# A change to a kernel

A Trainium2 kernel in Tile. Each change is traced through the code before it is run; then its result is given, and at the end why.

## The reference

~~~python
import numpy as np
import jax
import jax.numpy as jnp
def _softmax(x, axis=-1):
    return jax.nn.softmax(x, axis=axis)
def _gelu(x):
    return jax.nn.gelu(x, approximate=True)
def _silu(x):
    return jax.nn.silu(x)
def _sigmoid(x):
    return jax.nn.sigmoid(x)
def _layernorm(x, axis=-1, eps=1e-05):
    m = jnp.mean(x, axis=axis, keepdims=True)
    v = jnp.var(x, axis=axis, keepdims=True)
    return (x - m) / jnp.sqrt(v + eps)
def _scatter_add(tgt, idx, src, axis=0):
    return tgt.at[idx].add(src)
def _segment_sum(src, seg, n):
    return jax.ops.segment_sum(src, seg, n)
kernel_name = 'mk_macaron_d1_jaxref_r8_a52be8'
def setup_inputs(seed: int=0):
    np.random.seed(seed)
    _w = jnp.asarray
    def _L0_attn_setup():
        import jax, jax.numpy as jnp
        import numpy as np
        E = 256
        H = 3
        key = jax.random.key(seed)
        ks = jax.random.split(key, 6)
        B, N = (4, 256)
        x = jax.random.normal(ks[0], (B, N, E), dtype=jnp.float32)
        Wq = jax.random.normal(ks[1], (H, E, E), dtype=jnp.float32) * 0.02
        Wk = jax.random.normal(ks[2], (H, E, E), dtype=jnp.float32) * 0.02
        Wv = jax.random.normal(ks[3], (H, E, E), dtype=jnp.float32) * 0.02
        fc_w = jax.random.normal(ks[4], (E, E), dtype=jnp.float32) * 0.02
        fc_b = jax.random.normal(ks[5], (E,), dtype=jnp.float32) * 0.02
        return {'x': x, 'Wq': Wq, 'Wk': Wk, 'Wv': Wv, 'fc_w': fc_w, 'fc_b': fc_b}
    _L0_attn_in = _L0_attn_setup()
    def _L0_ffn_setup():
        import jax, jax.numpy as jnp
        import numpy as np
        B, S, H = (1, 128, 256)
        F = 128
        E = 16
        K = 2
        NS = 1
        ROUTE_SCALE = 1.0
        key = jax.random.key(seed)
        ks = jax.random.split(key, 8)
        def w(k, shape, fan_in):
            return jax.random.normal(k, shape, jnp.float32) * fan_in ** (-0.5)
        return {'hidden_states': jax.random.normal(ks[0], (B, S, H), jnp.float32), 'gate_w': w(ks[1], (H, E), H), 'expert_bias': jnp.zeros((E,), jnp.float32), 'shared_gate_w': w(ks[2], (H, F * NS), H), 'shared_up_w': w(ks[3], (H, F * NS), H), 'shared_down_w': w(ks[4], (F * NS, H), F * NS), 'experts_gate_up': w(ks[5], (E, H, 2 * F), H), 'experts_down': w(ks[6], (E, F, H), F)}
    _L0_ffn_in = _L0_ffn_setup()
    _d = {'L0_attn_x': _L0_attn_in['x'], 'L0_attn_Wq': _L0_attn_in['Wq'], 'L0_attn_Wk': _L0_attn_in['Wk'], 'L0_attn_Wv': _L0_attn_in['Wv'], 'L0_attn_fc_w': _L0_attn_in['fc_w'], 'L0_attn_fc_b': _L0_attn_in['fc_b'], 'L0_ffn_gate_w': _L0_ffn_in['gate_w'], 'L0_ffn_expert_bias': _L0_ffn_in['expert_bias'], 'L0_ffn_shared_gate_w': _L0_ffn_in['shared_gate_w'], 'L0_ffn_shared_up_w': _L0_ffn_in['shared_up_w'], 'L0_ffn_shared_down_w': _L0_ffn_in['shared_down_w'], 'L0_ffn_experts_gate_up': _L0_ffn_in['experts_gate_up'], 'L0_ffn_experts_down': _L0_ffn_in['experts_down']}
    _x0 = _d['L0_attn_x']
    _d['L0_attn_x'] = jax.random.normal(jax.random.fold_in(jax.random.key(seed), 1), (4, 512, 256), dtype=_x0.dtype)
    del _x0
    return _d
def reference(L0_attn_x, L0_attn_Wq, L0_attn_Wk, L0_attn_Wv, L0_attn_fc_w, L0_attn_fc_b, L0_ffn_gate_w, L0_ffn_expert_bias, L0_ffn_shared_gate_w, L0_ffn_shared_up_w, L0_ffn_shared_down_w, L0_ffn_experts_gate_up, L0_ffn_experts_down):
    def _L0_attn_ref(x, Wq, Wk, Wv, fc_w, fc_b):
        import jax, jax.numpy as jnp
        import numpy as np
        E = 256
        H = 3
        Q = jnp.einsum('bne,hde->hbnd', x, Wq)
        K = jnp.einsum('bne,hde->hbnd', x, Wk)
        V = jnp.einsum('bne,hde->hbnd', x, Wv)
        scale = 1.0 / jnp.sqrt(jnp.float32(E))
        scores = jnp.einsum('hbnd,hbmd->hbnm', Q, K) * scale
        w = jax.nn.softmax(scores, axis=2)
        attn = jnp.einsum('hbnm,hbmd->hbnd', w, V)
        mean = jnp.mean(attn, axis=0)
        return mean @ fc_w.T + fc_b
    def _L0_ffn_ref(hidden_states, gate_w, expert_bias, shared_gate_w, shared_up_w, shared_down_w, experts_gate_up, experts_down):
        import jax, jax.numpy as jnp
        import numpy as np
        B, S, H = (1, 128, 256)
        F = 128
        E = 16
        K = 2
        NS = 1
        ROUTE_SCALE = 1.0
        b, s, h = hidden_states.shape
        x = hidden_states.reshape(-1, h)
        T = x.shape[0]
        router_logits = (x @ gate_w).astype(jnp.float32)
        scores = jax.nn.sigmoid(router_logits)
        _, selected = jax.lax.top_k(scores + expert_bias[None, :], K)
        top_scores = jnp.take_along_axis(scores, selected, axis=1)
        top_scores = top_scores / (top_scores.sum(-1, keepdims=True) + 1e-20)
        top_scores = top_scores * ROUTE_SCALE
        shared = jax.nn.silu(x @ shared_gate_w) * (x @ shared_up_w) @ shared_down_w
        comb = jnp.zeros((T, E), jnp.float32).at[jnp.arange(T)[:, None], selected].add(top_scores)
        routed = jnp.zeros_like(x)
        for e in range(E):
            gu = x @ experts_gate_up[e]
            g, u = jnp.split(gu, 2, axis=-1)
            routed = routed + comb[:, e:e + 1] * (jax.nn.silu(g) * u @ experts_down[e])
        return (shared + routed).reshape(b, s, h)
    x = L0_attn_x
    x = x + 0.5 * _L0_ffn_ref(_layernorm(x, axis=-1), L0_ffn_gate_w, L0_ffn_expert_bias, L0_ffn_shared_gate_w, L0_ffn_shared_up_w, L0_ffn_shared_down_w, L0_ffn_experts_gate_up, L0_ffn_experts_down)
    x = x + _L0_attn_ref(_layernorm(x, axis=-1), L0_attn_Wq, L0_attn_Wk, L0_attn_Wv, L0_attn_fc_w, L0_attn_fc_b)
    x = x + 0.5 * _L0_ffn_ref(_layernorm(x, axis=-1), L0_ffn_gate_w, L0_ffn_expert_bias, L0_ffn_shared_gate_w, L0_ffn_shared_up_w, L0_ffn_shared_down_w, L0_ffn_experts_gate_up, L0_ffn_experts_down)
    return x
_drawn_inputs = setup_inputs
def setup_inputs(seed=0):
    import zlib
    import numpy as np
    out = dict(_drawn_inputs(seed))
    spreads = {'L0_ffn_expert_bias': (0.0, 0.1)}
    factors = {'L0_attn_Wq': 8.0,
     'L0_attn_Wk': 8.0,
     'L0_attn_Wv': 6.719,
     'L0_attn_fc_w': 7.094,
     'L0_attn_fc_b': 4.942}
    for name, (base, spread) in spreads.items():
        noise = np.random.default_rng([zlib.crc32(name.encode()), seed]).standard_normal(out[name].shape)
        drawn = base * np.exp(spread * noise) if base else spread * noise
        out[name] = jnp.asarray(drawn.astype(out[name].dtype))
    for name, factor in factors.items():
        out[name] = (out[name] * factor).astype(out[name].dtype)
    return out
~~~

## The kernel

This version passes the check below.

~~~python
from contextlib import ExitStack
import concourse.bass as bass
import concourse.tile as tile
from concourse import mybir
from concourse._compat import with_exitstack
from concourse.masks import make_identity
F32 = mybir.dt.float32
BF16 = mybir.dt.bfloat16
F16 = mybir.dt.float16
I32 = mybir.dt.int32
AF = mybir.ActivationFunctionType
ALU = mybir.AluOpType
AX = mybir.AxisListType
P = 128
@with_exitstack
def tile_macaron_block(
    ctx: ExitStack,
    tc: tile.TileContext,
    x: bass.AP,
    Wq: bass.AP,
    Wk: bass.AP,
    Wv: bass.AP,
    fc_w: bass.AP,
    fc_b: bass.AP,
    gate_w: bass.AP,
    expert_bias: bass.AP,
    shared_gate_w: bass.AP,
    shared_up_w: bass.AP,
    shared_down_w: bass.AP,
    experts_gate_up: bass.AP,
    experts_down: bass.AP,
    out: bass.AP,
):
    nc = tc.nc
    B, N, H = x.shape
    NH = Wq.shape[0]
    NE = gate_w.shape[1]
    F = shared_gate_w.shape[1]
    NJ = N // P
    NC = H // P
    NT = B * NJ
    NK = 2
    NS = (NK * NT * P + NE * (P - 1)) // P
    EPS = 1e-5
    BIG = 3.0e38
    MAGIC = 12582912.0
    CEIL = 0.5 - 1.0 / (2 * P)
    assert F == P and N == 512
    const = ctx.enter_context(tc.tile_pool(name="const", bufs=1))
    weights = ctx.enter_context(tc.tile_pool(name="weights", bufs=1))
    acts = ctx.enter_context(tc.tile_pool(name="acts", bufs=1))
    small = ctx.enter_context(tc.tile_pool(name="small", bufs=4))
    route = ctx.enter_context(tc.tile_pool(name="route", bufs=1))
    work = ctx.enter_context(tc.tile_pool(name="work", bufs=2))
    att = ctx.enter_context(tc.tile_pool(name="att", bufs=2))
    dram = ctx.enter_context(tc.tile_pool(name="dram", bufs=1, space=bass.MemoryType.DRAM))
    psum = ctx.enter_context(tc.tile_pool(name="psum", bufs=3, space=bass.MemoryType.PSUM))
    xs = []
    for b in range(B):
        xb = acts.tile([P, NJ, H], F32, tag=f"x{b}", name=f"x{b}")
        nc.sync.dma_start(out=xb, in_=x[b].rearrange("(p j) h -> p j h", j=NJ))
        xs.append(xb)
    def load_rows(dram, name, eng):
        t = weights.tile([P, NC, dram.shape[1]], F32, tag=name, name=name)
        eng.dma_start(out=t, in_=dram.rearrange("(c p) f -> p c f", p=P))
        return t
    wr = load_rows(gate_w, "wr", nc.scalar)
    bias_bc = const.tile([P, NE], F32, tag="bias_bc", name="bias_bc")
    nc.scalar.dma_start(out=bias_bc, in_=expert_bias.partition_broadcast(P))
    sg = load_rows(shared_gate_w, "sg", nc.scalar)
    su = load_rows(shared_up_w, "su", nc.scalar)
    sd = weights.tile([P, H], F32, tag="sd", name="sd")
    nc.scalar.dma_start(out=sd, in_=shared_down_w)
    fcb_bc = const.tile([P, H], F32, tag="fcb_bc", name="fcb_bc")
    nc.sync.dma_start(out=fcb_bc, in_=fc_b.partition_broadcast(P))
    fcw = load_rows(fc_w, "fcw", nc.sync)
    watts = []
    for h in range(NH):
        wh = att.tile([P, 3, NC, H], F32, tag="ex", name=f"w{h}", bufs=3)
        for i, w in enumerate((Wq, Wk, Wv)):
            nc.sync.dma_start(out=wh[:, i], in_=w[h].rearrange("(c p) f -> p c f", p=P))
        watts.append([wh[:, i] for i in range(3)])
    gu = weights.tile([P, NE, NC, 2 * F], F32, tag="gu", name="gu")
    dn = weights.tile([P, NE, H], F32, tag="dn", name="dn")
    for e in range(NE):
        nc.sync.dma_start(
            out=gu[:, e], in_=experts_gate_up[e].rearrange("(c p) f -> p c f", p=P)
        )
        nc.sync.dma_start(out=dn[:, e], in_=experts_down[e])
    ident = const.tile([P, P], F32, tag="ident", name="ident")
    make_identity(nc, ident)
    eps = const.tile([P, 1], F32, tag="eps", name="eps")
    nc.gpsimd.memset(eps, EPS)
    def iota(name, pattern, base, mult, dtype=F32):
        n = 1
        for _, k in pattern:
            n *= k
        t = const.tile([P, n], dtype, tag=name, name=name)
        nc.gpsimd.iota(
            t, pattern=pattern, base=base, channel_multiplier=mult,
            allow_small_or_imprecise_dtypes=True,
        )
        return t
    rev = iota("rev", [[-1, NE]], NE, 0)
    col = iota("col", [[1, P]], 0, 0)
    cols = iota("cols", [[1, NS]], 0, 0)
    tok = iota("tok", [[P, NT]], 0, 1)
    ones = const.tile([P, P], BF16, tag="ones", name="ones")
    nc.gpsimd.memset(ones, 1.0)
    one_e = const.tile([P, NE], F32, tag="one_e", name="one_e")
    nc.gpsimd.memset(one_e, 1.0)
    row = iota("row", [[0, 1]], 0, 1)
    before = const.tile([P, P], BF16, tag="before", name="before")
    nc.vector.tensor_scalar(before, col, row[:, 0:1], None, ALU.is_gt)
    def layernorm_T(b, which, keep=None):
        n = f"{which}_{b}"
        mv = small.tile([P, NJ, 2], F32, tag="mv", name=f"mv_{n}")
        for j in range(NJ):
            st = small.tile([P, 6], F32, tag="st", name=f"st_{n}_{j}")
            nc.vector.bn_stats(out=st, in_=xs[b][:, j, :])
            nc.vector.bn_aggr(out=mv[:, j, :], in_=st)
        std = small.tile([P, NJ], F32, tag="std", name=f"std_{n}")
        nc.scalar.activation(std, mv[:, :, 1], AF.Sqrt, bias=eps)
        rstd = small.tile([P, NJ], F32, tag="rstd", name=f"rstd_{n}")
        nc.vector.reciprocal(rstd, std)
        pts = [psum.tile([P, N], F32, tag="dn", name=f"pt_{n}_{c}") for c in range(NC)]
        xn = work.tile([P, NJ, H], F32, tag="xn", name=f"xn_{n}")
        for j in range(NJ):
            nc.vector.tensor_scalar(
                xn[:, j, :], xs[b][:, j, :], mv[:, j, 0:1], rstd[:, j : j + 1],
                ALU.subtract, ALU.mult,
            )
            for c in range(NC):
                nc.tensor.transpose(
                    pts[c][:, j * P : (j + 1) * P], xn[:, j, c * P : (c + 1) * P], ident
                )
        if keep is not None:
            nc.scalar.dma_start(
                out=keep[b * N : (b + 1) * N, :].rearrange("(j p) h -> p j h", p=P), in_=xn
            )
        xnT = acts.tile([P, NC, N], F32, tag=f"xnT{b}", name=f"xnT_{n}")
        nc.scalar.copy(xnT[:, 0, :], pts[0])
        nc.vector.tensor_copy(xnT[:, 1, :], pts[1])
        return xnT
    class Ffn:
        def __init__(self, which):
            self.w = which
            self.xn_d = dram.tile([NT * P, H], F32, tag=f"xn_d_{which}", name=f"xn_d_{which}")
            self.y_d = dram.tile([NS * P, H], F32, tag=f"y_d_{which}", name=f"y_d_{which}")
            self.xnT = {}
            self.psr = psum.tile([P, 512], F32, tag="rt", name=f"psr_{which}", bufs=1)
            self.one = route.tile([P, NK, NT, NE], F32, tag="one", name=f"one_{which}")
            self.fl = route.tile([P, NK, NT], F32, tag="fl", name=f"fl_{which}")
            self.rm = route.tile([P, NK, NT], F32, tag="rm", name=f"rm_{which}")
            self.wk = route.tile([P, NK, NT], F32, tag="wk", name=f"wk_{which}")
            self.m = route.tile([P, NT, NE], BF16, tag="m", name=f"m_{which}")
            self.cum = route.tile([P, NT + 1, NE], BF16, tag="cum", name=f"cum_{which}")
            self.hot = route.tile([P, NK, NT, P], F16, tag="hot", name=f"hot_{which}")
            nc.gpsimd.memset(self.cum[:, 0, :], 0.0)
        def router(self, b):
            w = self.w
            xnT = self.xnT[b] = layernorm_T(b, f"ln{w}", self.xn_d)
            ts = slice(b * NJ, (b + 1) * NJ)
            for j in range(NJ):
                t = b * NJ + j
                for c in range(NC):
                    nc.tensor.matmul(
                        self.psr[:, t * NE : (t + 1) * NE],
                        xnT[:, c, j * P : (j + 1) * P],
                        wr[:, c, :],
                        start=(c == 0),
                        stop=(c == NC - 1),
                    )
            def t3(name):
                return small.tile([P, NJ, NE], F32, tag=name, name=f"{name}_{w}_{b}", bufs=2)
            def tk(name):
                return small.tile([P, NK, NJ], F32, tag=name, name=f"{name}_{w}_{b}", bufs=2)
            def t2(name):
                return small.tile([P, NJ], F32, tag=name, name=f"{name}_{w}_{b}", bufs=2)
            def over_e(t):
                return t.unsqueeze(2).to_broadcast([P, NJ, NE])
            def over_t(t):
                return t.unsqueeze(1).to_broadcast([P, NJ, NE])
            def over_k(t):
                return t.unsqueeze(1).to_broadcast([P, NK, NJ, NE])
            s = t3("s")
            nc.scalar.activation(
                s,
                self.psr[:, b * NJ * NE : (b + 1) * NJ * NE].rearrange("p (t e) -> p t e", e=NE),
                AF.Sigmoid,
            )
            key = t3("key")
            nc.vector.tensor_tensor(key, s, over_t(bias_bc), ALU.add)
            for k in range(NK):
                top, first = t2(f"top{k}"), t2(f"first{k}")
                eq, one = t3(f"eq{k}"), self.one[:, k, ts, :]
                nc.vector.tensor_reduce(top, key, AX.X, ALU.max)
                nc.vector.tensor_tensor(eq, key, over_e(top), ALU.is_equal)
                nc.vector.tensor_tensor(eq, eq, over_t(rev), ALU.mult)
                nc.vector.tensor_reduce(first, eq, AX.X, ALU.max)
                nc.vector.tensor_tensor(one, over_t(rev), over_e(first), ALU.is_equal)
                if k == 0:
                    nc.vector.scalar_tensor_tensor(key, one, -BIG, key, ALU.mult, ALU.add)
            m = self.m[:, ts, :]
            nc.vector.tensor_tensor(m, self.one[:, 0, ts, :], self.one[:, 1, ts, :], ALU.add)
            for j in range(NJ):
                t = b * NJ + j
                nc.vector.tensor_tensor(
                    self.cum[:, t + 1, :], self.cum[:, t, :], self.m[:, t, :], ALU.add
                )
            rank = self.psk = psum.tile([P, 512], F32, tag="rk", name=f"psk_{w}_{b}", bufs=1)
            n = NJ * NE
            nc.tensor.matmul(rank[:, 0:n], before, m, start=True, stop=False)
            nc.tensor.matmul(rank[:, 0:n], ones, self.cum[:, ts, :], start=False, stop=True)
            if b == B - 1:
                nc.tensor.matmul(rank[:, n : n + NE], ones, self.cum[:, NT, :], start=True, stop=True)
            rank3 = rank[:, 0:n].rearrange("p (t e) -> p t e", e=NE)
            rk = small.tile([P, NK, NJ, NE], F32, tag="rk", name=f"rk_{w}_{b}", bufs=2)
            nc.vector.tensor_tensor(rk, self.one[:, :, ts, :], over_k(rank3), ALU.mult)
            r = tk("r")
            nc.vector.tensor_reduce(r, rk, AX.X, ALU.add)
            fl, rm = self.fl[:, :, ts], self.rm[:, :, ts]
            a, c = tk("a"), tk("c")
            nc.vector.tensor_scalar(a, r, 1.0 / P, -CEIL, ALU.mult, ALU.add)
            nc.vector.tensor_scalar(c, a, MAGIC, None, ALU.add)
            nc.vector.tensor_scalar(fl, c, -MAGIC, None, ALU.add)
            nc.vector.scalar_tensor_tensor(rm, fl, -float(P), r, ALU.mult, ALU.add)
            for k in range(NK):
                for j in range(NJ):
                    t = b * NJ + j
                    nc.vector.tensor_scalar(
                        self.hot[:, k, t, :], col, self.rm[:, k, t : t + 1], None, ALU.is_equal
                    )
            sk4 = small.tile([P, NK, NJ, NE], F32, tag="sk4", name=f"sk4_{w}_{b}", bufs=2)
            sk, den, rec = tk("sk"), t2("den"), t2("rec")
            nc.vector.tensor_tensor(sk4, self.one[:, :, ts, :], over_k(s), ALU.mult)
            nc.vector.tensor_reduce(sk, sk4, AX.X, ALU.add)
            nc.vector.tensor_tensor(den, sk[:, 0, :], sk[:, 1, :], ALU.add)
            nc.vector.tensor_scalar(den, den, 1e-20, None, ALU.add)
            nc.vector.reciprocal(rec, den)
            nc.vector.scalar_tensor_tensor(
                self.wk[:, :, ts], sk, 0.5,
                rec.unsqueeze(1).to_broadcast([P, NK, NJ]), ALU.mult, ALU.mult,
            )
        def table(self):
            w = self.w
            def te(name, dtype=F32):
                return route.tile([P, NE], dtype, tag=name, name=f"{name}_{w}")
            n = NJ * NE
            a, c, nt, incl, off = te("na"), te("nc"), te("nt"), te("incl"), te("off")
            nc.vector.tensor_scalar(a, self.psk[:, n : n + NE], 1.0 / P, CEIL, ALU.mult, ALU.add)
            nc.vector.tensor_scalar(c, a, MAGIC, None, ALU.add)
            nc.vector.tensor_scalar(nt, c, -MAGIC, None, ALU.add)
            nc.vector.tensor_tensor_scan(incl, one_e, nt, 0.0, ALU.mult, ALU.add)
            nc.vector.tensor_tensor(off, incl, nt, ALU.subtract)
            oq4 = route.tile([P, NK * NT, NE], F32, tag="oq4", name=f"oq4_{w}")
            q = route.tile([P, NK * NT], F32, tag="q", name=f"q_{w}")
            nc.vector.tensor_tensor(
                oq4, self.one.rearrange("p k t e -> p (k t) e"),
                off.unsqueeze(1).to_broadcast([P, NK * NT, NE]), ALU.mult,
            )
            nc.vector.tensor_reduce(q, oq4, AX.X, ALU.add)
            fl = self.fl.rearrange("p k t -> p (k t)")
            nc.vector.tensor_tensor(q, q, fl, ALU.add)
            ps = psum.tile([P, NS], F32, tag="rk", name=f"pst_{w}", bufs=1)
            mine = route.tile([P, NK * NT, NS], F16, tag="mine", name=f"mine_{w}")
            for i in range(NK * NT):
                t = i % NT
                nc.vector.tensor_scalar(
                    mine[:, i, :], cols, q[:, i : i + 1], tok[:, t : t + 1],
                    ALU.is_equal, ALU.mult,
                )
                nc.tensor.matmul(
                    ps, self.hot[:, i // NT, t, :], mine[:, i, :],
                    start=(i == 0), stop=(i == NK * NT - 1),
                )
            self.src = route.tile([P, NS], I32, tag="src", name=f"src_{w}")
            nc.vector.tensor_copy(self.src, ps)
            le = route.tile([1, NS, NE], F32, tag="le", name=f"le_{w}")
            ei = route.tile([1, NS], F32, tag="ei", name=f"ei_{w}")
            nc.vector.tensor_tensor(
                le, incl[0:1, :].unsqueeze(1).to_broadcast([1, NS, NE]),
                cols[0:1, :].unsqueeze(2).to_broadcast([1, NS, NE]), ALU.is_le,
            )
            nc.vector.tensor_reduce(ei, le, AX.X, ALU.add)
            self.eidx = route.tile([1, NS], I32, tag="eidx", name=f"eidx_{w}")
            nc.vector.tensor_scalar(self.eidx, ei, float(NE - 1), None, ALU.min)
            self.slot = route.tile([P, NK * NT], I32, tag="slot", name=f"slot_{w}")
            nc.vector.scalar_tensor_tensor(
                self.slot, q, float(P), self.rm.rearrange("p k t -> p (k t)"), ALU.mult, ALU.add
            )
        def shared(self, b):
            n = f"{self.w}_{b}"
            pg = psum.tile([P, N], F32, tag="mm", name=f"pg_{n}")
            pu = psum.tile([P, N], F32, tag="mm", name=f"pu_{n}")
            for ps, wt in ((pg, sg), (pu, su)):
                for c in range(NC):
                    nc.tensor.matmul(
                        ps, wt[:, c, :], self.xnT[b][:, c, :], start=(c == 0), stop=(c == NC - 1)
                    )
            h = work.tile([P, N], F32, tag="h", name=f"h_{n}")
            g = work.tile([P, N], F32, tag="g", name=f"g_{n}")
            nc.scalar.activation(g, pg, AF.Sigmoid)
            nc.vector.tensor_tensor(g, g, pg, ALU.mult)
            nc.vector.tensor_tensor(h, g, pu, ALU.mult)
            for j0 in range(0, NJ, 2):
                po = psum.tile([P, 2, H], F32, tag="dn", name=f"po_{n}_{j0}")
                for j in (j0, j0 + 1):
                    nc.tensor.matmul(
                        po[:, j - j0, :], h[:, j * P : (j + 1) * P], sd, start=True, stop=True
                    )
                xp = xs[b][:, j0 : j0 + 2, :]
                nc.vector.scalar_tensor_tensor(xp, po, 0.5, xp, ALU.mult, ALU.add)
        def experts(self):
            w = self.w
            def gather(i):
                xg = work.tile([P, H], F32, tag="xg", name=f"xg_{w}_{i}", bufs=6)
                nc.gpsimd.indirect_dma_start(
                    out=xg, out_offset=None, in_=self.xn_d,
                    in_offset=bass.IndirectOffsetOnAxis(ap=self.src[:, i : i + 1], axis=0),
                )
                return xg
            def turn(i, xg):
                pt = psum.tile([P, NC, P], F32, tag="dn", name=f"pxt_{w}_{i}")
                for c in range(NC):
                    nc.tensor.transpose(pt[:, c, :], xg[:, c * P : (c + 1) * P], ident)
                xt = work.tile([P, NC, P], F32, tag="xt", name=f"xt_{w}_{i}", bufs=3)
                nc.scalar.copy(xt, pt)
                return xt
            def up(i, xt):
                e = nc.values_load(
                    self.eidx[0:1, i : i + 1], engines=(mybir.EngineType.PE,),
                    min_val=0, max_val=NE - 1,
                    skip_runtime_bounds_check_because="the table is a count of experts, clamped",
                )
                pg = psum.tile([P, 2 * F], F32, tag="mm", name=f"peg_{w}_{i}")
                for c in range(NC):
                    nc.tensor.matmul(
                        pg, xt[:, c, :], gu[:, bass.ds(e, 1), c, :],
                        start=(c == 0), stop=(c == NC - 1),
                    )
                sig = work.tile([P, F], F32, tag="sig", name=f"sig_{w}_{i}")
                h = work.tile([P, F], F32, tag="eh", name=f"eh_{w}_{i}", bufs=3)
                nc.scalar.activation(sig, pg[:, 0:F], AF.Sigmoid)
                nc.vector.tensor_tensor(sig, sig, pg[:, 0:F], ALU.mult)
                nc.vector.tensor_tensor(h, sig, pg[:, F : 2 * F], ALU.mult)
                return e, h
            def down(i, e, h):
                pt = psum.tile([P, P], F32, tag="dn", name=f"pht_{w}_{i}")
                nc.tensor.transpose(pt, h, ident)
                hT = work.tile([P, P], F32, tag="hT", name=f"hT_{w}_{i}", bufs=3)
                nc.vector.tensor_copy(hT, pt)
                py = psum.tile([P, H], F32, tag="mm", name=f"pey_{w}_{i}")
                nc.tensor.matmul(py, hT, dn[:, bass.ds(e, 1), :], start=True, stop=True)
                y = work.tile([P, H], F32, tag="ey", name=f"ey_{w}_{i}", bufs=4)
                nc.scalar.copy(y, py)
                nc.sync.dma_start(out=self.y_d[i * P : (i + 1) * P, :], in_=y)
            xts, hs = {}, {}
            for i in range(NS + 2):
                if i < NS:
                    xts[i] = turn(i, gather(i))
                if 0 <= i - 1 < NS:
                    hs[i - 1] = up(i - 1, xts.pop(i - 1))
                if i - 2 >= 0:
                    down(i - 2, *hs.pop(i - 2))
        def combine(self, b):
            for j in range(NJ):
                t = b * NJ + j
                for k in range(NK):
                    yg = work.tile([P, H], F32, tag="xg", name=f"yg_{self.w}_{t}_{k}", bufs=6)
                    i = k * NT + t
                    nc.gpsimd.indirect_dma_start(
                        out=yg, out_offset=None, in_=self.y_d,
                        in_offset=bass.IndirectOffsetOnAxis(ap=self.slot[:, i : i + 1], axis=0),
                    )
                    xj = xs[b][:, j, :]
                    nc.vector.scalar_tensor_tensor(
                        xj, yg, self.wk[:, k, t : t + 1], xj, ALU.mult, ALU.add
                    )
    ffn = Ffn(0)
    for b in range(B):
        ffn.router(b)
    ffn.table()
    fcT = weights.tile([P, NC, H], F32, tag="fcT", name="fcT")
    for c in range(NC):
        pt = psum.tile([P, H], F32, tag="dn", name=f"ptfc_{c}")
        for o in range(NC):
            nc.tensor.transpose(
                pt[:, o * P : (o + 1) * P], fcw[:, o, c * P : (c + 1) * P], ident
            )
        nc.vector.tensor_copy(fcT[:, c, :], pt)
    A, G = [], []
    for h in range(NH):
        wq, wk, wv = watts[h]
        for res, name, lhs, rhs, by in (
            (A, "A", wq, wk, float(H) ** -0.5),
            (G, "G", wv, fcT, 1.0 / NH),
        ):
            t = weights.tile([P, NC, H], F32, tag=f"{name}{h}", name=f"{name}{h}")
            pw = psum.tile([P, NC, H], F32, tag="mm", name=f"pw{name}{h}")
            for ec in range(NC):
                for c in range(NC):
                    nc.tensor.matmul(
                        pw[:, ec, :], lhs[:, c, ec * P : (ec + 1) * P], rhs[:, c, :],
                        start=(c == 0), stop=(c == NC - 1),
                    )
            nc.scalar.mul(t, pw, by)
            res.append(t)
    for b in range(B // 2):
        ffn.shared(b)
    ffn.experts()
    ffn.combine(0)
    for b in range(B // 2, B):
        ffn.shared(b)
    ffn2 = Ffn(1)
    att_xnT = {}
    att_xnT[0] = layernorm_T(0, "lna")
    for b in range(B):
        xnT = att_xnT[b]
        fcb4 = fcb_bc.unsqueeze(1).to_broadcast([P, NJ, H])
        nc.gpsimd.tensor_tensor(xs[b], xs[b], fcb4, ALU.add)
        ys = []
        for h in range(NH):
            y = att.tile([P, NC, N], F32, tag="y", name=f"y_{b}_{h}", bufs=4)
            for fc in range(NC):
                py = psum.tile([P, N], F32, tag="mm", name=f"py_{b}_{h}_{fc}")
                for c in range(NC):
                    nc.tensor.matmul(
                        py, A[h][:, c, fc * P : (fc + 1) * P], xnT[:, c, :],
                        start=(c == 0), stop=(c == NC - 1),
                    )
                nc.vector.tensor_copy(y[:, fc, :], py)
            ys.append(y)
        es, rzs = [], []
        for h in range(NH):
            ex = att.tile([P, NJ, N], F32, tag="ex", name=f"ex_{b}_{h}", bufs=3)
            nmax = small.tile([P, NJ], F32, tag="nmax", name=f"nmax_{b}_{h}")
            z = small.tile([P, NJ], F32, tag="z", name=f"z_{b}_{h}")
            rz = small.tile([P, NJ], F32, tag="rz", name=f"rz_{b}_{h}")
            for m in range(NJ):
                pscore = psum.tile([P, N], F32, tag="mm", name=f"psc_{b}_{h}_{m}")
                for c in range(NC):
                    nc.tensor.matmul(
                        pscore, xnT[:, c, m * P : (m + 1) * P], ys[h][:, c, :],
                        start=(c == 0), stop=(c == NC - 1),
                    )
                nc.vector.tensor_reduce(
                    nmax[:, m : m + 1], pscore, AX.X, ALU.max, negate=True
                )
                nc.scalar.activation(
                    ex[:, m, :], pscore, AF.Exp,
                    bias=nmax[:, m : m + 1], accum_out=z[:, m : m + 1],
                )
            nc.vector.reciprocal(rz, z)
            es.append(ex)
            rzs.append(rz)
        if b + 1 < B:
            ffn.combine(b + 1)
            att_xnT[b + 1] = layernorm_T(b + 1, "lna")
        if b > 0:
            ffn2.router(b - 1)
        vs = []
        for h in range(NH):
            v = att.tile([P, NJ, H], F32, tag="y", name=f"v_{b}_{h}", bufs=4)
            for m in range(NJ):
                pv = psum.tile([P, H], F32, tag="mm", name=f"pv_{b}_{h}_{m}")
                for c in range(NC):
                    nc.tensor.matmul(
                        pv, xnT[:, c, m * P : (m + 1) * P], G[h][:, c, :],
                        start=(c == 0), stop=(c == NC - 1),
                    )
                nc.vector.tensor_scalar(
                    v[:, m, :], pv, rzs[h][:, m : m + 1], None, ALU.mult
                )
            vs.append(v)
        for j in range(NJ):
            pa = psum.tile([P, H], F32, tag="dn", name=f"pa_{b}_{j}")
            for h in range(NH):
                for m in range(NJ):
                    nc.tensor.matmul(
                        pa, es[h][:, m, j * P : (j + 1) * P], vs[h][:, m, :],
                        start=(h == 0 and m == 0), stop=(h == NH - 1 and m == NJ - 1),
                    )
            xj = xs[b][:, j, :]
            nc.vector.tensor_tensor(xj, xj, pa, ALU.add)
    ffn2.router(B - 1)
    ffn2.table()
    for b in range(B):
        ffn2.shared(b)
    ffn2.experts()
    for b in range(B):
        ffn2.combine(b)
        nc.sync.dma_start(out=out[b].rearrange("(p j) h -> p j h", j=NJ), in_=xs[b])
_INS = [
    "L0_attn_x", "L0_attn_Wq", "L0_attn_Wk", "L0_attn_Wv", "L0_attn_fc_w", "L0_attn_fc_b",
    "L0_ffn_gate_w", "L0_ffn_expert_bias", "L0_ffn_shared_gate_w", "L0_ffn_shared_up_w",
    "L0_ffn_shared_down_w", "L0_ffn_experts_gate_up", "L0_ffn_experts_down",
]
_OUTS = [((4, 512, 256), "float32")]
def kernel(**inputs):
    import numpy as _np
    import concourse.bacc as _bacc
    import concourse.tile as _tile
    from concourse import mybir as _mybir
    from concourse.bass_utils import run_bass_kernel_spmd as _run
    nc = _bacc.Bacc("TRN2", target_bir_lowering=False, num_devices=1)
    arrays, args = {}, []
    for name in _INS:
        a = _np.ascontiguousarray(inputs[name])
        arrays[f"in_{name}_dram"] = a
        args.append(nc.dram_tensor(f"in_{name}_dram", a.shape, _mybir.dt.from_np(a.dtype), kind="ExternalInput").ap())
    for i, (shape, dtype) in enumerate(_OUTS):
        dt = _mybir.dt.from_np(_np.dtype(dtype))
        args.append(nc.dram_tensor(f"out_{i}_dram", shape, dt, kind="ExternalOutput").ap())
    with _tile.TileContext(nc) as tc:
        tile_macaron_block(tc, *args)
    r = _run(nc, [arrays], core_ids=[0])
    got = tuple(r.results[0][f"out_{i}_dram"] for i in range(len(_OUTS)))
    return got[0]
~~~

## The check

Each version is built for the chip and then run in the instruction-level simulator with its race detector on. The run must end, and the outputs must be finite and agree with the reference within bounds. A version can fail by a data race, a semaphore race, a deadlock, NaN or inf, wrong values, a read of memory that it has not written, or a refusal by the build. The simulator fills memory that was never written with NaN and refuses most reads of bytes that still belong to an earlier tile. Tile gives a tile its slot at its first write; tiles of one tag take their slots in the order in which the code first writes them, while other ready work may be reordered; a deadlock over slots is found when the kernel is built.

## Change 1, to the kernel above

~~~diff
--- before.py
+++ after.py
@@ -2,6 +2,7 @@
 import concourse.bass as bass
 import concourse.tile as tile
 from concourse import mybir
+from concourse.bass_types import dram_disjoint_views
 from concourse._compat import with_exitstack
 from concourse.masks import make_identity
 F32 = mybir.dt.float32
@@ -41,6 +42,9 @@
     NT = B * NJ
     NK = 2
     NS = (NK * NT * P + NE * (P - 1)) // P
+    T = NT * P
+    W = H + 2
+    ROWS = (NE - 1) * T + NS * P
     EPS = 1e-5
     BIG = 3.0e38
     MAGIC = 12582912.0
@@ -103,8 +107,15 @@
         return t
     rev = iota("rev", [[-1, NE]], NE, 0)
     col = iota("col", [[1, P]], 0, 0)
-    cols = iota("cols", [[1, NS]], 0, 0)
-    tok = iota("tok", [[P, NT]], 0, 1)
+    spare = iota("spare", [[P, NS]], NK * T, 1)
+    place = iota("place", [[T, NK], [N, B], [1, NJ]], 0, NJ, I32)
+    place = place.rearrange("p (k t) -> p k t", k=NK)
+    region = const.tile([P, NE], BF16, tag="region", name="region")
+    nc.gpsimd.memset(region, 0.0)
+    nc.gpsimd.iota(
+        region[0:1, :], pattern=[[T, NE]], base=0, channel_multiplier=0,
+        allow_small_or_imprecise_dtypes=True,
+    )
     ones = const.tile([P, P], BF16, tag="ones", name="ones")
     nc.gpsimd.memset(ones, 1.0)
     one_e = const.tile([P, NE], F32, tag="one_e", name="one_e")
@@ -112,7 +123,7 @@
     row = iota("row", [[0, 1]], 0, 1)
     before = const.tile([P, P], BF16, tag="before", name="before")
     nc.vector.tensor_scalar(before, col, row[:, 0:1], None, ALU.is_gt)
-    def layernorm_T(b, which, keep=None):
+    def layernorm_T(b, which):
         n = f"{which}_{b}"
         mv = small.tile([P, NJ, 2], F32, tag="mv", name=f"mv_{n}")
         for j in range(NJ):
@@ -124,42 +135,40 @@
         rstd = small.tile([P, NJ], F32, tag="rstd", name=f"rstd_{n}")
         nc.vector.reciprocal(rstd, std)
         pts = [psum.tile([P, N], F32, tag="dn", name=f"pt_{n}_{c}") for c in range(NC)]
-        xn = work.tile([P, NJ, H], F32, tag="xn", name=f"xn_{n}")
+        xn = work.tile([P, NK, NJ, W], F32, tag="xn", name=f"xn_{n}")
         for j in range(NJ):
             nc.vector.tensor_scalar(
-                xn[:, j, :], xs[b][:, j, :], mv[:, j, 0:1], rstd[:, j : j + 1],
+                xn[:, 0, j, 0:H], xs[b][:, j, :], mv[:, j, 0:1], rstd[:, j : j + 1],
                 ALU.subtract, ALU.mult,
             )
             for c in range(NC):
                 nc.tensor.transpose(
-                    pts[c][:, j * P : (j + 1) * P], xn[:, j, c * P : (c + 1) * P], ident
-                )
-        if keep is not None:
-            nc.scalar.dma_start(
-                out=keep[b * N : (b + 1) * N, :].rearrange("(j p) h -> p j h", p=P), in_=xn
-            )
+                    pts[c][:, j * P : (j + 1) * P], xn[:, 0, j, c * P : (c + 1) * P], ident
+                )
         xnT = acts.tile([P, NC, N], F32, tag=f"xnT{b}", name=f"xnT_{n}")
         nc.scalar.copy(xnT[:, 0, :], pts[0])
         nc.vector.tensor_copy(xnT[:, 1, :], pts[1])
-        return xnT
+        return xnT, xn
     class Ffn:
         def __init__(self, which):
             self.w = which
-            self.xn_d = dram.tile([NT * P, H], F32, tag=f"xn_d_{which}", name=f"xn_d_{which}")
-            self.y_d = dram.tile([NS * P, H], F32, tag=f"y_d_{which}", name=f"y_d_{which}")
+            self.xn_d = dram.tile([ROWS, W], F32, tag=f"xn_d_{which}", name=f"xn_d_{which}")
+            self.y_d = dram.tile(
+                [NK * T + NS * P, H], F32, tag=f"y_d_{which}", name=f"y_d_{which}"
+            )
+            self.xn_v = dram_disjoint_views(self.xn_d, NK * NT)
+            self.y_v = dram_disjoint_views(self.y_d, NS)
             self.xnT = {}
             self.psr = psum.tile([P, 512], F32, tag="rt", name=f"psr_{which}", bufs=1)
             self.one = route.tile([P, NK, NT, NE], F32, tag="one", name=f"one_{which}")
-            self.fl = route.tile([P, NK, NT], F32, tag="fl", name=f"fl_{which}")
-            self.rm = route.tile([P, NK, NT], F32, tag="rm", name=f"rm_{which}")
-            self.wk = route.tile([P, NK, NT], F32, tag="wk", name=f"wk_{which}")
             self.m = route.tile([P, NT, NE], BF16, tag="m", name=f"m_{which}")
             self.cum = route.tile([P, NT + 1, NE], BF16, tag="cum", name=f"cum_{which}")
-            self.hot = route.tile([P, NK, NT, P], F16, tag="hot", name=f"hot_{which}")
             nc.gpsimd.memset(self.cum[:, 0, :], 0.0)
         def router(self, b):
             w = self.w
-            xnT = self.xnT[b] = layernorm_T(b, f"ln{w}", self.xn_d)
+            xnT, xn = layernorm_T(b, f"ln{w}")
+            self.xnT[b] = xnT
+            nc.scalar.copy(xn[:, 1, :, 0:H], xn[:, 0, :, 0:H])
             ts = slice(b * NJ, (b + 1) * NJ)
             for j in range(NJ):
                 t = b * NJ + j
@@ -210,8 +219,9 @@
                 )
             rank = self.psk = psum.tile([P, 512], F32, tag="rk", name=f"psk_{w}_{b}", bufs=1)
             n = NJ * NE
-            nc.tensor.matmul(rank[:, 0:n], before, m, start=True, stop=False)
-            nc.tensor.matmul(rank[:, 0:n], ones, self.cum[:, ts, :], start=False, stop=True)
+            nc.tensor.matmul(rank[:, 0:n], ones, over_t(region), start=True, stop=False)
+            nc.tensor.matmul(rank[:, 0:n], ones, self.cum[:, ts, :], start=False, stop=False)
+            nc.tensor.matmul(rank[:, 0:n], before, m, start=False, stop=True)
             if b == B - 1:
                 nc.tensor.matmul(rank[:, n : n + NE], ones, self.cum[:, NT, :], start=True, stop=True)
             rank3 = rank[:, 0:n].rearrange("p (t e) -> p t e", e=NE)
@@ -219,18 +229,8 @@
             nc.vector.tensor_tensor(rk, self.one[:, :, ts, :], over_k(rank3), ALU.mult)
             r = tk("r")
             nc.vector.tensor_reduce(r, rk, AX.X, ALU.add)
-            fl, rm = self.fl[:, :, ts], self.rm[:, :, ts]
-            a, c = tk("a"), tk("c")
-            nc.vector.tensor_scalar(a, r, 1.0 / P, -CEIL, ALU.mult, ALU.add)
-            nc.vector.tensor_scalar(c, a, MAGIC, None, ALU.add)
-            nc.vector.tensor_scalar(fl, c, -MAGIC, None, ALU.add)
-            nc.vector.scalar_tensor_tensor(rm, fl, -float(P), r, ALU.mult, ALU.add)
-            for k in range(NK):
-                for j in range(NJ):
-                    t = b * NJ + j
-                    nc.vector.tensor_scalar(
-                        self.hot[:, k, t, :], col, self.rm[:, k, t : t + 1], None, ALU.is_equal
-                    )
+            pos = small.tile([P, NK, NJ], I32, tag="pos", name=f"pos_{w}_{b}", bufs=2)
+            nc.vector.tensor_copy(pos, r)
             sk4 = small.tile([P, NK, NJ, NE], F32, tag="sk4", name=f"sk4_{w}_{b}", bufs=2)
             sk, den, rec = tk("sk"), t2("den"), t2("rec")
             nc.vector.tensor_tensor(sk4, self.one[:, :, ts, :], over_k(s), ALU.mult)
@@ -239,55 +239,60 @@
             nc.vector.tensor_scalar(den, den, 1e-20, None, ALU.add)
             nc.vector.reciprocal(rec, den)
             nc.vector.scalar_tensor_tensor(
-                self.wk[:, :, ts], sk, 0.5,
+                xn[:, :, :, H + 1], sk, 0.5,
                 rec.unsqueeze(1).to_broadcast([P, NK, NJ]), ALU.mult, ALU.mult,
             )
+            nc.gpsimd.tensor_copy(xn[:, :, :, H].bitcast(I32), place[:, :, ts])
+            for k in range(NK):
+                for j in range(NJ):
+                    nc.gpsimd.indirect_dma_start(
+                        out=self.xn_v[k * NT + b * NJ + j],
+                        out_offset=bass.IndirectOffsetOnAxis(ap=pos[:, k, j : j + 1], axis=0),
+                        in_=xn[:, k, j, :], in_offset=None,
+                    )
         def table(self):
             w = self.w
-            def te(name, dtype=F32):
-                return route.tile([P, NE], dtype, tag=name, name=f"{name}_{w}")
+            def te(name, n=NE, dtype=F32):
+                return route.tile([P, n], dtype, tag=name, name=f"{name}_{w}")
             n = NJ * NE
-            a, c, nt, incl, off = te("na"), te("nc"), te("nt"), te("incl"), te("off")
-            nc.vector.tensor_scalar(a, self.psk[:, n : n + NE], 1.0 / P, CEIL, ALU.mult, ALU.add)
+            cnt = te("cnt")
+            a, c, nt, incl = te("na"), te("nc"), te("nt"), te("incl")
+            nc.vector.tensor_copy(cnt, self.psk[:, n : n + NE])
+            nc.vector.tensor_scalar(a, cnt, 1.0 / P, CEIL, ALU.mult, ALU.add)
             nc.vector.tensor_scalar(c, a, MAGIC, None, ALU.add)
             nc.vector.tensor_scalar(nt, c, -MAGIC, None, ALU.add)
             nc.vector.tensor_tensor_scan(incl, one_e, nt, 0.0, ALU.mult, ALU.add)
-            nc.vector.tensor_tensor(off, incl, nt, ALU.subtract)
-            oq4 = route.tile([P, NK * NT, NE], F32, tag="oq4", name=f"oq4_{w}")
-            q = route.tile([P, NK * NT], F32, tag="q", name=f"q_{w}")
-            nc.vector.tensor_tensor(
-                oq4, self.one.rearrange("p k t e -> p (k t) e"),
-                off.unsqueeze(1).to_broadcast([P, NK * NT, NE]), ALU.mult,
-            )
-            nc.vector.tensor_reduce(q, oq4, AX.X, ALU.add)
-            fl = self.fl.rearrange("p k t -> p (k t)")
-            nc.vector.tensor_tensor(q, q, fl, ALU.add)
-            ps = psum.tile([P, NS], F32, tag="rk", name=f"pst_{w}", bufs=1)
-            mine = route.tile([P, NK * NT, NS], F16, tag="mine", name=f"mine_{w}")
-            for i in range(NK * NT):
-                t = i % NT
-                nc.vector.tensor_scalar(
-                    mine[:, i, :], cols, q[:, i : i + 1], tok[:, t : t + 1],
-                    ALU.is_equal, ALU.mult,
-                )
-                nc.tensor.matmul(
-                    ps, self.hot[:, i // NT, t, :], mine[:, i, :],
-                    start=(i == 0), stop=(i == NK * NT - 1),
-                )
-            self.src = route.tile([P, NS], I32, tag="src", name=f"src_{w}")
-            nc.vector.tensor_copy(self.src, ps)
-            le = route.tile([1, NS, NE], F32, tag="le", name=f"le_{w}")
-            ei = route.tile([1, NS], F32, tag="ei", name=f"ei_{w}")
-            nc.vector.tensor_tensor(
-                le, incl[0:1, :].unsqueeze(1).to_broadcast([1, NS, NE]),
-                cols[0:1, :].unsqueeze(2).to_broadcast([1, NS, NE]), ALU.is_le,
-            )
+            M = NE - 1
+            le, skip, le_s = te("le", M), te("skip", M), te("le_s", M)
+            ei, rows = te("ei", 1), te("rows", 1)
+            self.eidx, self.row0 = te("eidx", 1, I32), te("row0", 1, I32)
+            nc.vector.tensor_scalar(le, incl[:, 0:M], row[:, 0:1], None, ALU.is_le)
+            nc.vector.tensor_scalar(skip, nt[:, 0:M], -float(P), float(T), ALU.mult, ALU.add)
             nc.vector.tensor_reduce(ei, le, AX.X, ALU.add)
-            self.eidx = route.tile([1, NS], I32, tag="eidx", name=f"eidx_{w}")
-            nc.vector.tensor_scalar(self.eidx, ei, float(NE - 1), None, ALU.min)
-            self.slot = route.tile([P, NK * NT], I32, tag="slot", name=f"slot_{w}")
+            nc.vector.tensor_tensor(le_s, le, skip, ALU.mult)
+            nc.vector.tensor_reduce(rows, le_s, AX.X, ALU.add)
+            nc.vector.tensor_copy(self.eidx, ei)
             nc.vector.scalar_tensor_tensor(
-                self.slot, q, float(P), self.rm.rearrange("p k t -> p (k t)"), ALU.mult, ALU.add
+                self.row0, row, float(P), rows, ALU.mult, ALU.add
+            )
+            ends, step, le_e = te("ends"), te("step", M), te("le_e", M)
+            past, left = te("past", 1), te("left", 1)
+            diag = te("diag", NS, BF16)
+            self.used, self.free = te("used", NS, I32), te("free", NS, I32)
+            nc.vector.tensor_tensor(ends, incl, nt, ALU.subtract)
+            nc.vector.scalar_tensor_tensor(ends, ends, float(P), cnt, ALU.mult, ALU.add)
+            nc.vector.tensor_tensor(step, ends[:, 1:NE], ends[:, 0:M], ALU.subtract)
+            nc.vector.tensor_tensor(le_e, le, step, ALU.mult)
+            nc.vector.tensor_reduce(past, le_e, AX.X, ALU.add)
+            nc.vector.tensor_tensor(past, past, ends[:, 0:1], ALU.add)
+            nc.vector.scalar_tensor_tensor(left, row, -float(P), past, ALU.mult, ALU.add)
+            nc.vector.tensor_scalar(left, left, 0.0, float(P), ALU.max, ALU.min)
+            nc.vector.tensor_scalar(diag, ident[:, 0:NS], left[:, 0:1], None, ALU.mult)
+            pv = psum.tile([P, NS], F32, tag="rk", name=f"pleft_{w}", bufs=1)
+            nc.tensor.matmul(pv, ones, diag, start=True, stop=True)
+            nc.vector.tensor_scalar(self.used, pv, row[:, 0:1], -1.0, ALU.is_gt, ALU.mult)
+            nc.vector.scalar_tensor_tensor(
+                self.free, pv, row[:, 0:1], spare, ALU.is_le, ALU.mult
             )
         def shared(self, b):
             n = f"{self.w}_{b}"
@@ -313,12 +318,14 @@
                 nc.vector.scalar_tensor_tensor(xp, po, 0.5, xp, ALU.mult, ALU.add)
         def experts(self):
             w = self.w
-            def gather(i):
-                xg = work.tile([P, H], F32, tag="xg", name=f"xg_{w}_{i}", bufs=6)
-                nc.gpsimd.indirect_dma_start(
-                    out=xg, out_offset=None, in_=self.xn_d,
-                    in_offset=bass.IndirectOffsetOnAxis(ap=self.src[:, i : i + 1], axis=0),
-                )
+            def load(i):
+                xg = work.tile([P, W], F32, tag="xg", name=f"xg_{w}_{i}", bufs=8)
+                r = nc.values_load(
+                    self.row0[i : i + 1, 0:1], engines=(mybir.EngineType.SP,),
+                    min_val=0, max_val=ROWS - P,
+                    skip_runtime_bounds_check_because="no tile lies behind the last region",
+                )
+                nc.sync.dma_start(out=xg, in_=self.xn_d[bass.ds(r, P), :])
                 return xg
             def turn(i, xg):
                 pt = psum.tile([P, NC, P], F32, tag="dn", name=f"pxt_{w}_{i}")
@@ -329,7 +336,7 @@
                 return xt
             def up(i, xt):
                 e = nc.values_load(
-                    self.eidx[0:1, i : i + 1], engines=(mybir.EngineType.PE,),
+                    self.eidx[i : i + 1, 0:1], engines=(mybir.EngineType.PE,),
                     min_val=0, max_val=NE - 1,
                     skip_runtime_bounds_check_because="the table is a count of experts, clamped",
                 )
@@ -345,7 +352,7 @@
                 nc.vector.tensor_tensor(sig, sig, pg[:, 0:F], ALU.mult)
                 nc.vector.tensor_tensor(h, sig, pg[:, F : 2 * F], ALU.mult)
                 return e, h
-            def down(i, e, h):
+            def down(i, xg, e, h):
                 pt = psum.tile([P, P], F32, tag="dn", name=f"pht_{w}_{i}")
                 nc.tensor.transpose(pt, h, ident)
                 hT = work.tile([P, P], F32, tag="hT", name=f"hT_{w}_{i}", bufs=3)
@@ -353,30 +360,33 @@
                 py = psum.tile([P, H], F32, tag="mm", name=f"pey_{w}_{i}")
                 nc.tensor.matmul(py, hT, dn[:, bass.ds(e, 1), :], start=True, stop=True)
                 y = work.tile([P, H], F32, tag="ey", name=f"ey_{w}_{i}", bufs=4)
-                nc.scalar.copy(y, py)
-                nc.sync.dma_start(out=self.y_d[i * P : (i + 1) * P, :], in_=y)
-            xts, hs = {}, {}
+                nc.scalar.mul(y, py, xg[:, H + 1 : W])
+                to = work.tile([P, 1], I32, tag="to", name=f"to_{w}_{i}", bufs=4)
+                nc.vector.tensor_tensor(
+                    to, xg[:, H : H + 1].bitcast(I32), self.used[:, i : i + 1], ALU.bitwise_and
+                )
+                nc.vector.tensor_tensor(to, to, self.free[:, i : i + 1], ALU.bitwise_or)
+                nc.gpsimd.indirect_dma_start(
+                    out=self.y_v[i], out_offset=bass.IndirectOffsetOnAxis(ap=to, axis=0),
+                    in_=y, in_offset=None,
+                )
+            xgs, xts, hs = {}, {}, {}
             for i in range(NS + 2):
                 if i < NS:
-                    xts[i] = turn(i, gather(i))
+                    xgs[i] = load(i)
+                    xts[i] = turn(i, xgs[i])
                 if 0 <= i - 1 < NS:
                     hs[i - 1] = up(i - 1, xts.pop(i - 1))
                 if i - 2 >= 0:
-                    down(i - 2, *hs.pop(i - 2))
+                    down(i - 2, xgs.pop(i - 2), *hs.pop(i - 2))
         def combine(self, b):
-            for j in range(NJ):
-                t = b * NJ + j
-                for k in range(NK):
-                    yg = work.tile([P, H], F32, tag="xg", name=f"yg_{self.w}_{t}_{k}", bufs=6)
-                    i = k * NT + t
-                    nc.gpsimd.indirect_dma_start(
-                        out=yg, out_offset=None, in_=self.y_d,
-                        in_offset=bass.IndirectOffsetOnAxis(ap=self.slot[:, i : i + 1], axis=0),
-                    )
-                    xj = xs[b][:, j, :]
-                    nc.vector.scalar_tensor_tensor(
-                        xj, yg, self.wk[:, k, t : t + 1], xj, ALU.mult, ALU.add
-                    )
+            for k in range(NK):
+                yg = att.tile([P, NJ, H], F32, tag="y", name=f"yg_{self.w}_{b}_{k}", bufs=4)
+                r = k * T + b * N
+                nc.sync.dma_start(
+                    out=yg, in_=self.y_d[r : r + N, :].rearrange("(p j) h -> p j h", j=NJ)
+                )
+                nc.vector.tensor_tensor(xs[b], xs[b], yg, ALU.add)
     ffn = Ffn(0)
     for b in range(B):
         ffn.router(b)
@@ -414,7 +424,7 @@
         ffn.shared(b)
     ffn2 = Ffn(1)
     att_xnT = {}
-    att_xnT[0] = layernorm_T(0, "lna")
+    att_xnT[0], _ = layernorm_T(0, "lna")
     for b in range(B):
         xnT = att_xnT[b]
         fcb4 = fcb_bc.unsqueeze(1).to_broadcast([P, NJ, H])
@@ -456,7 +466,7 @@
             rzs.append(rz)
         if b + 1 < B:
             ffn.combine(b + 1)
-            att_xnT[b + 1] = layernorm_T(b + 1, "lna")
+            att_xnT[b + 1], _ = layernorm_T(b + 1, "lna")
         if b > 0:
             ffn2.router(b - 1)
         vs = []
~~~

### Trace

1. The hunks, in order.
 - The import adds `dram_disjoint_views`. The constants become T=2048, W=258 and ROWS=15*2048+47*128=36736, with NS=6128//128=47.
 - The constant tiles `cols` and `tok` go; `spare`, `place` and `region` come.
 - `layernorm_T` drops `keep`, and `xn` grows to [P,2,4,258].
 - `Ffn.__init__` gets a larger `xn_d` and `y_d` plus views, and loses `fl`, `rm`, `wk` and `hot`.
 - `router` adds a third rank matmul, `pos`, two extra columns in `xn`, and eight scatters.
 - `table` is rewritten and yields `eidx`, `row0`, `used` and `free`; tag `rk` now holds `pleft`.
 - `experts` uses a register-addressed load in place of the gather and scatters `y`.
 - `combine` uses plain loads into tag `y`.

2. Space. `xn` goes from 4096 to 8256 B per slot, two slots: +8320. `xg` goes from 6*1024 to 8*1032: +2112. `hot` frees 8192, `mine` 3008, `oq4` 2048 and the old `le` 3008. The total shrinks. PSUM tags stay at dn 3, mm 3, rt 1 and rk 1, which is eight banks.

3. Is `region` exact in BF16? The values are 2048*e with e up to 15, so four significant bits suffice. Only partition 0 is non-zero, so `ones` times `region` gives 2048*e in every partition. The three matmuls form one group (start, middle, stop); the later `rank[:, n : n + NE]` group clears bits only after the first has finished. The sum is below 2^24, so `pos` = 2048*e + rank is exact.

4. Can two tokens share a row? Within an expert the rank is the count of earlier tokens, by `cum` for previous tiles and `before` for the same tile. A token's two experts differ because `key` gets -BIG at the first. A count is at most 2048, so regions do not overlap. Every destination is unique, as the Trainium skill requires for a scatter within one DMA.

5. Is a scattered row complete? Columns 0:256 of half 0 come from `tensor_scalar`, and of half 1 from `nc.scalar.copy(xn[:, 1, :, 0:H], ...)`. Column 256 comes from `nc.gpsimd.tensor_copy(xn[:, :, :, H].bitcast(I32), place...)`, and column 257 from the weight expression. All are written before the scatter, and Tile tracks `xn` and `pos`. The source row has no hole.

6. Does `place` match the layout? Its value is k*2048 + b*512 + 4p + j. `x` is loaded as `"(p j) h"`, so token (p,j) is row 4p+j. `combine` reads rows k*T+b*N with the same rearrangement, so the layouts agree.

7. The table, by hand. Say expert 0 has 200 tokens: nt=2, incl[0]=2, skip[0]=2048-256=1792. Tile 0: le is all 0, ei=0, row0=0. Tile 1: row0=128. Tile 2: le[0]=1, ei=1, row0=256+1792=2048, which is region 1. Tile 46, if unused: ei=15 and row0=46*128+15*2048-128*incl[14], at most 36608 = ROWS-P. The load is in bounds.
 `ends[0]`=200, so left is 200 clamped to 128 for tile 0, 72 for tile 1. `diag` holds 0..128, exact in BF16, and `ones` broadcasts it. `used` is -1 for p<72 in tile 1, and `free` is 4096+128+p for p>=72. The scatter rows of y are unique and stay below 4096+6016.

8. Which rows of `xn_d` are written before the load? Exactly 4096 rows: 32 scatters of 128 rows. Nothing printed clears `xn_d`. In the example, tile 1 is loaded by `nc.sync.dma_start(out=xg, in_=self.xn_d[bass.ds(r, P), :])` with rows 128..255, whereas expert 0 wrote only rows 0..199. Rows 200..255 were never written by anything.

9. Is that avoidable for some inputs? 47 tiles cover 6016 rows; only 4096 assignments exist. Each loaded row range is distinct, so at least 1920 loaded rows are unwritten, whatever the routing. The old code filled padded slots with source 0, a valid token row, through the zero entries of `ps`; that protection left with the matmul table.

10. Where do those rows go? `turn` transposes all 128 partitions of `xg`, including the unwritten ones, so the PE reads NaN. Then `up` multiplies them, `sig` and `h` hold NaN rows, `down` transposes again, and `nc.scalar.mul(y, py, xg[:, H + 1 : W])` scales by an unwritten value. If the PE transpose is pure movement, NaN stays in its own token's row. The Trainium skill says a transpose uses an identity operand, but does not say how NaN behaves in its sums.

11. Does the masking close it? `used` is 0 for those rows, so AND gives 0 whatever the bits, and OR gives the spare row. Those bytes land at rows from 4096 up, and `combine` reads only rows below 4096. With pure movement the outputs would be finite. The mask protects the address and the result; it does not prevent the load of the unwritten rows or their use by PE, ScalarE and VectorE.

12. Ordering of the DRAM traffic. The views let scatters overlap one another, which is safe by the distinct rows of steps 4 and 7. The load and `combine` go through `self.xn_d` and `self.y_d`; how a view is ordered against its parent lies in the helper, which is not printed, and no verdict rests on it.

13. Slots of tag `y`. Three `ys` and then two `yg`: the second `yg` needs one of the four slots released, and the last readers of `ys[0]` are the score matmuls written earlier. The `v` tiles follow; a slot held by a `ys` comes free after the score matmuls, and one held by a `yg` after its add. Tag `xn` has two slots; a reuse waits for earlier scatters or transposes that depend only on work written earlier. `pleft` takes `rk` after `cnt` has been copied out of `psk`. No cycle appears.

14. Operand rules. The GpSimd copy touches only SBUF (`place`, `xn`). Each VectorE op on `pv` has one PSUM tensor input. The bitwise ops run on int32 raw bits.

15. Weighing. The routing, row arithmetic and slots hold up. The certain event on every schedule is the first expert load that covers padding: it reads DRAM rows that nothing wrote, and the NaN then enters the PE. The check names that read as a failure. A pass remains possible if the simulator tolerates such rows while they stay off the output, which the masks seem designed for. The forecast is a failure by a read of never-written memory, with NaN on the way as its visible form.

Verdict before the run: it reads memory that it has not written, or goes out of bounds (chance of passing: 40 in 100).

### Result

The version produced NaN or inf.

~~~text
NonfiniteError: xn_d_0_175 has 17286 nan elements, 52.34375%
~~~

## Trying a fix

Step 8 found this. The 17286 NaN elements are 67 rows of `W`=258, and 67/128 is 52.34375%: one load from `xn_d` with 61 written rows. The repair must write every loadable row before the scatters, since padding rows are known only after `table`.

~~~diff
--- before.py
+++ after.py
@@ -113,4 +113,6 @@
     region = const.tile([P, NE], BF16, tag="region", name="region")
     nc.gpsimd.memset(region, 0.0)
+    blank = const.tile([P, W], F32, tag="blank", name="blank")
+    nc.gpsimd.memset(blank, 0.0)
     nc.gpsimd.iota(
         region[0:1, :], pattern=[[T, NE]], base=0, channel_multiplier=0,
@@ -159,4 +161,10 @@
             self.xn_v = dram_disjoint_views(self.xn_d, NK * NT)
             self.y_v = dram_disjoint_views(self.y_d, NS)
+            for r in range(0, ROWS, T):
+                n = min(T, ROWS - r)
+                nc.scalar.dma_start(
+                    out=self.xn_d[r : r + n, :].rearrange("(g p) w -> p g w", p=P),
+                    in_=blank.unsqueeze(1).to_broadcast([P, n // P, W]),
+                )
             self.xnT = {}
             self.psr = psum.tile([P, 512], F32, tag="rt", name=f"psr_{which}", bufs=1)
~~~

Eighteen DMAs cover all 36736 rows of each `xn_d`: seventeen of 2048 rows and one of 1920. Padding then has zero data, index and weight, and `used` and `free` send it to spare rows. `blank` costs 1032 B. `combine` reads only the 4096 assigned rows of `y_d`, so no fill is due there. The main risk is whether writes through `xn_v` wait for a fill through the parent; the helper is not printed. Chance of passing: 76 in 100.

The patched version passed the check.

The run confirms that the fill makes the loaded rows finite, with no race reported; it was not run on a chip. The patch cures the fault and keeps the whole change, at the price of filling 36736 rows per layer where 6016 are loaded. Two statements made before the patch go too far. "known only after `table`": the counts stand in `rank[:, n : n + NE]` from the last `router`. "must write every loadable row before the scatters": only the loaded padding needs writing, before its load.

## Why change 1 failed

The check decides the case: memory never written holds NaN, and a load of it fails whether or not its results are used later. Before the change a padding slot gathered token row 0, so no read met an unwritten row.

On a chip the rows would hold old bytes, whose results `used` and `free` send to unread rows. Whether old NaN bits would spread through the identity transpose is left open here.

The trace in hindsight. The forecast was right. Steps 8 and 9 decided it, and both hold. Step 7's 200-token expert is an assumed example. The result settles step 15's doubt whether the simulator would tolerate such rows while the masks keep them off the output: it does not. Step 10's path into the PE, which step 15 calls certain, is not shown by the run, since the report names `xn_d` itself. Step 12 leaves the ordering of views against their parent to the unprinted helper; the patched version fills through the parent and scatters through the views, and it passed with the race detector on. No second fault showed.

To carry over. When a gather by valid indices becomes a load of whole blocks from a scattered buffer, count rows written against rows loaded: masking the results later does not write the padding rows that this check inspects.
